# A change to a kernel

A Trainium2 kernel in Tile for eight cores. Each change is traced through the code before it is run; then its result is given, and at the end why.

## The inputs

From the reference program:

~~~python
kernel_name = 'mk_adj_ffn_d1_adj_r2_de0d4d'
~~~

The reference program's inputs, by name, type and shape, before any split over the cores:

~~~text
x: bfloat16 [4096, 128]
adj: bfloat16 [4096, 4096]
L0_gnn_neigh_W: bfloat16 [128, 128]
L0_gnn_lin_W: bfloat16 [128, 256]
L0_ffn_ln1_w: bfloat16 [128]
L0_ffn_ln2_w: bfloat16 [128]
L0_ffn_wq: bfloat16 [128, 128]
L0_ffn_wk: bfloat16 [64, 128]
L0_ffn_wv: bfloat16 [64, 128]
L0_ffn_wo: bfloat16 [128, 128]
L0_ffn_router_w: bfloat16 [8, 128]
L0_ffn_w1: bfloat16 [8, 341, 128]
L0_ffn_w2: bfloat16 [8, 128, 341]
L0_ffn_w3: bfloat16 [8, 341, 128]
~~~

## The kernel

This version passes the check below. Parts that the changes do not touch are left out, as marked.

~~~python
import numpy as np
from contextlib import ExitStack
import concourse.bass as bass
import concourse.tile as tile
from concourse import mybir
from concourse.masks import make_identity
BF = mybir.dt.bfloat16
F32 = mybir.dt.float32
FR = mybir.dt.float32r
I32 = mybir.dt.int32
ACTF = mybir.ActivationFunctionType
OP = mybir.AluOpType
AX = mybir.AxisListType
N = 4096
C = 128
NT = 512
HD = 32
NE = 8
HID = 341
GROUPS = [list(range(8))]
SUB = [(0, 114), (114, 114), (228, 113)]
def input_shard_spec():
    return {}
def _tables():
# ... lines 25 to 29 left out
    for r in range(8):
        cs[r, :, 0, :] = np.tile(cos[r::8].T, (4, 1))
        cs[r, :, 1, :] = np.tile(sin[r::8].T, (4, 1))
# ... lines 33 to 40 left out
def kernel(tc, ins, outs):
# ... lines 42 to 48 left out
    def rsqrt_ops(pool, v, n, tag):
        y = pool.tile([128, n], F32, tag=tag + "y", name=tag + "y")
        h = pool.tile([128, n], F32, tag=tag + "h", name=tag + "h")
        t = pool.tile([128, n], F32, tag=tag + "t", name=tag + "t")
        eng = nc.vector
        ops = [
            lambda: eng.tensor_scalar(h[:], v, -0.5, None, op0=OP.mult),
            lambda: eng.tensor_scalar(y[:].bitcast(I32), v.bitcast(I32), -0.5, float(0x5F3759DF), op0=OP.mult, op1=OP.add),
        ]
        for _ in range(2):
            ops += [
                lambda: eng.tensor_tensor(t[:], y[:], y[:], op=OP.mult),
                lambda: eng.tensor_tensor(t[:], t[:], h[:], op=OP.mult),
                lambda: eng.scalar_tensor_tensor(y[:], t[:], 1.5, y[:], op0=OP.add, op1=OP.mult),
            ]
        return y, ops
    def rsqrt(pool, v, n, tag):
        y, ops = rsqrt_ops(pool, v, n, tag)
        for f in ops:
            f()
        return y
    def rsqrt_pool(pool, v, n, tag):
        y = pool.tile([128, n], F32, tag=tag + "y", name=tag + "y")
        h = pool.tile([128, n], F32, tag=tag + "h", name=tag + "h")
        t = pool.tile([128, n], F32, tag=tag + "t", name=tag + "t")
# ... lines 74 to 76 left out
        for _ in range(2):
# ... lines 78 to 82 left out
    with ExitStack() as es:
        cp = es.enter_context(tc.sbuf_pool(name="const", bufs=1))
        wk_ = es.enter_context(tc.sbuf_pool(name="work", bufs=2))
        ident = cp.tile([128, 128], BF, name="ident")
        ident32 = cp.tile([128, 128], F32, name="ident32")
        fold = cp.tile([128, 64], BF, name="fold")
        maskf = cp.tile([128, 19], F32, name="maskf")
        ln1 = cp.tile([128, 1], BF, name="ln1")
        ln2 = cp.tile([128, 1], BF, name="ln2")
        ln1f = cp.tile([128, 1], F32, name="ln1f")
        ln2f = cp.tile([128, 1], F32, name="ln2f")
        W1T = cp.tile([128, NE * HID + 1], BF, name="W1T")
        W3T = cp.tile([128, NE * HID + 1], BF, name="W3T")
        W2T = cp.tile([114, 24, C], BF, name="W2T")
        adjw = cp.tile([128, 512], BF, name="adjw")
        WoA = cp.tile([64, 4, 130], F32, name="WoA")
        RwT = cp.tile([128, 8], F32, name="RwT")
        Qst = cp.tile([97, 4, 2, 304], FR, name="Qst")
        snd = [cp.tile([128, 384], FR, name=f"snd{i}") for i in range(2)]
        x1 = cp.tile([128, 4, C], F32, name="x1")
        xnr = cp.tile([128, 4, C], F32, name="xnr")
        KG = [cp.tile([128, 8, 384], FR, name="KG")] * 2
# ... lines 105 to 107 left out
        nw = gpe.tile([128, C], BF, name="nw")
        lw = gpe.tile([128, 2 * C], BF, name="lw")
        wq = gpe.tile([128, C], BF, name="wq")
        wkv = gpe.tile([128, C], BF, name="wkv")
        wo = gpe.tile([128, C], BF, name="wo")
        rw = gpe.tile([8, C], BF, name="rw")
        xo = gpe.tile([128, 4, C], BF, name="xo")
        WqT = gpe.tile([128, 2, C], FR, name="WqT")
        WkT = gpe.tile([128, 2, C], FR, name="WkT")
        WvT = gpe.tile([128, C], FR, name="WvT")
        L1T = gpe.tile([128, C], F32, name="L1T")
        L2T = gpe.tile([128, C], F32, name="L2T")
        nwc = gpe.tile([128, C], F32, name="nwc")
        MM = gpe.tile([128, 129], F32, name="MM")
        cs = gpe.tile([128, 2, NT], F32, name="cs")
        w1n = gpe.tile([128, 22, C], BF, name="w1n")
        w3n = gpe.tile([128, 22, C], BF, name="w3n")
        w2n = gpe.tile([128, NE, HID + 1], BF, name="w2n")
        xzf = gpe.tile([128, 4, C], F32, name="xzf")
        fo = gpe.tile([128, 4, C], F32, name="fo")
        foS = gpe.tile([128, 4, C], FR, name="foS")
        foT = gpe.tile([128, 4, C], F32, name="foT")
        fA = gae.tile([128, 32, C], FR, name="fA")
        adj_t = [gae.tile([128, N], BF, name=f"adj{b}") for b in range(4)]
# ... lines 132 to 136 left out
        def load_adj(b):
            for hf in range(2):
                nc.sync.dma_start(
                    out=adj_t[b][:, 2048 * hf:2048 * hf + 2048],
                    in_=adjv[bass.ds(pid, 1), b, :, 2048 * hf:2048 * hf + 2048].rearrange("o p j -> (o p) j"))
# ... lines 142 to 150 left out
        gate = gpe.tile([1, 4], F32, name="gate")
        nwl = gpe.tile([128, 1], F32, name="nwl")
# ... lines 153 to 156 left out
        chk = cp.tile([128, 20], F32, name="chk")
        ones1 = cp.tile([128, 1], F32, name="ones1")
        flag = cp.tile([1, 1], I32, name="flag")
# ... lines 160 to 168 left out
        st = gpe.tile([128, 4, 6], F32, name="st")
# ... lines 170 to 172 left out
        dm = gpe.tile([128, 4], F32, name="dm")
        mean = gpe.tile([128, 4], F32, name="mean")
        var = gpe.tile([128, 4], F32, name="var")
# ... lines 176 to 210 left out
        bankf = [lambda: ppe.tile([128, 512], F32, tag="mi", name="mi", bufs=3),
                 lambda: ppe.tile([128, 1024], BF, tag="tr", name="tr", bufs=3)]
        def bank():
            return bankf[0]()
        def trbank():
            return bankf[1]()
        ats = {}
        nev = [0]
        def T(P, g, i):
            if i == 0:
                ats[P, g] = gae.tile([128, 8, 2, 128], FR, tag="at", name="at", bufs=5)
# ... lines 222 to 228 left out
            if P == 0 and nev[0] % 2 == 1:
                nc.vector.tensor_copy(at[:, :, i, :], src)
            else:
                nc.scalar.copy(at[:, :, i, :], src)
            nev[0] += 1
        pAs = {}
        def M(P, g):
            if g == 0:
                pAs[P] = ppe.tile([128, 512], F32, tag="A", name="pA", bufs=2)
            at = ats.pop((P, g))
            for m in range(8):
                k = 8 * g + m
                nc.tensor.matmul(pAs[P][:, 0:256], lhsT=fA[:, k, :], rhs=at[:, m].rearrange("p i t -> p (i t)"),
                                 start=(k == 0), stop=(k == 31))
        def smalls1():
            p = trbank()
            nc.tensor.transpose(p[:, 0:128], lw[:, 0:128], ident[:])
            nc.tensor.transpose(p[:, 128:256], lw[:, 128:256], ident[:])
            nc.scalar.copy(L1T[:], p[:, 0:128])
            nc.scalar.copy(L2T[:], p[:, 128:256])
            pm = bank()
            nc.tensor.matmul(pm[:, 0:128], lhsT=nwc[:], rhs=L2T[:], start=True, stop=True)
            nc.scalar.copy(MM[:, 0:128], pm[:, 0:128])
# ... lines 252 to 268 left out
        def smalls3():
            p = trbank()
            nc.tensor.transpose(p[:, 0:128], wo[:], ident[:])
            nc.tensor.transpose(p[0:128, 128:136], rw[:], ident[0:8, 0:8])
            for h in range(4):
                nc.scalar.copy(WoA[0:32, h, 0:128], p[32 * h:32 * h + 32, 0:128])
            nc.scalar.copy(RwT[:], p[:, 128:136])
        def ownf1():
            p = bank()
            for b in range(4):
                nc.tensor.transpose(p[:, 128 * b:128 * b + 128], fo[:, b, :], ident32[:])
            nc.scalar.copy(foT[:].rearrange("p b c -> p (b c)"), p[:])
        def ownf2():
            pz = bank()
            for b in range(4):
                nc.tensor.matmul(pz[:, 128 * b:128 * b + 128], lhsT=foT[:, b, :], rhs=L1T[:], start=True, stop=True)
            nc.vector.tensor_tensor(xzf[:].rearrange("p b c -> p (b c)"), xo[:].rearrange("p b c -> p (b c)"), pz[:], op=OP.add)
        ATs = {}
        def evac_A(P):
            ATs[P] = wk_.tile([128, 2, 128], F32, tag="AT", name="AT")
            nc.vector.tensor_copy(ATs[P][:].rearrange("p i t -> p (i t)"), pAs.pop(P)[:, 0:256])
        xnf = {}
        def chain(P, qfirst):
            bs = (2 * P, 2 * P + 1)
            AT = ATs[P]
# ... lines 294 to 297 left out
            rd = wk_.tile([128, 2], F32, tag="rd", name="rd")
            nc.vector.tensor_scalar(rd[:], pzv[:, :, 128], 1.0, None, op0=OP.add)
            nc.vector.reciprocal(rd[:], rd[:])
            s6 = wk_.tile([128, 2, 6], F32, tag="s6", name="s6")
            mv = wk_.tile([128, 2, 2], F32, tag="mv", name="mv")
            va = wk_.tile([128, 2, 2], F32, tag="va", name="va")
# ... lines 304 to 310 left out
            nc.vector.tensor_scalar(va[:, 1, :], mv[:, :, 1], 1.0 + 1e-6, 1e-11, op0=OP.mult, op1=OP.add)
            yield
            r2, ops = rsqrt_ops(wk_, va[:].rearrange("p a b -> p (a b)"), 4, "rb")
            hb = wk_.tile([128, 2, C], F32, tag="hb", name="hb")
            for i, b in enumerate(bs):
                ops.append(lambda i=i, b=b: nc.vector.tensor_scalar(hb[:, i, :], x1[:, b, :], mv[:, i, 0:1], r2[:, 2 + i:3 + i],
                                                                    op0=OP.subtract, op1=OP.mult))
            if P == 0:
                for f in ops:
                    f()
            else:
                for f in ops:
                    f()
                    yield
            def xn():
                for i, b in enumerate(bs):
                    nc.gpsimd.tensor_scalar(xnr[:, b, :], x1[:, b, :], mv[:, i, 0:1], r2[:, i:i + 1], op0=OP.subtract, op1=OP.mult)
            xnf[P] = xn
            yield
            p = bank()
            for i in range(2):
                nc.tensor.transpose(p[:, 128 * i:128 * i + 128], hb[:, i, :], ident32[:])
            hT = wk_.tile([128, 2, 256], FR, tag="hT", name="hT")
# ... lines 334 to 336 left out
            def proj(dst, w):
                for l in range(2):
                    nc.tensor.matmul(dst, lhsT=w, rhs=hT[:, l, :], start=(l == 0), stop=(l == 1))
            yield
            tb = slice(256 * P, 256 * P + 256)
            def kpart():
# ... lines 343 to 350 left out
                t1 = wk_.tile([128, 256], F32, tag="t1", name="t1", bufs=1)
                t2 = wk_.tile([128, 256], F32, tag="t2", name="t2", bufs=1)
                nc.vector.tensor_tensor(t1[:], pkv[:, 0, :], cs[:, 0, tb], op=OP.mult)
                nc.vector.tensor_tensor(t2[:], pkv[:, 1, :], cs[:, 1, tb], op=OP.mult)
                (nc.scalar.copy if P == 0 else nc.vector.tensor_copy)(sv, pv[:, 0:256])
                nc.vector.tensor_tensor(sd, t1[:], t2[:], op=OP.add)
                nc.vector.tensor_tensor(t1[:], t1[:], t2[:], op=OP.add)
# ... lines 358 to 361 left out
            def qpart():
# ... lines 363 to 366 left out
                q1 = wk_.tile([128, 256], F32, tag="q1", name="q1", bufs=1)
                q2 = wk_.tile([128, 256], F32, tag="q2", name="q2", bufs=1)
                qh = wk_.tile([128, 256], FR, tag="qh", name="qh", bufs=1)
                yield
                nc.vector.tensor_tensor(q1[:], pqv[:, 0, :], cs[:, 0, tb], op=OP.mult)
                yield
                nc.vector.tensor_tensor(q2[:], pqv[:, 1, :], cs[:, 1, tb], op=OP.mult)
                yield
                nc.vector.tensor_tensor(q1[:], q1[:], q2[:], op=OP.add)
                yield
                nc.vector.tensor_copy(qh[:], q1[:])
                for h in range(4):
                    hs = slice(32 * h, 32 * h + 32)
                    if P == 0:
                        nc.scalar.copy(Qst[0:32, h, P, 0:256], qh[hs, :].bitcast(F32))
                        nc.gpsimd.tensor_copy(Qst[32:64, h, P, 0:256], qh[hs, :].bitcast(F32))
                    else:
                        for k in range(2):
                            nc.sync.dma_start(out=Qst[32 * k:32 * k + 32, h, P, 0:256].bitcast(F32), in_=qh[hs, :].bitcast(F32))
                yield
                for h in range(4):
                    hs = slice(32 * h, 32 * h + 32)
                    nc.vector.tensor_tensor(Qst[64:96, h, P, 0:256], q1[hs, :], qh[hs, :].bitcast(F32), op=OP.subtract)
                    yield
            for f in ((qpart, kpart) if qfirst else (kpart, qpart)):
                r = f()
                if r is not None:
                    yield from r
                else:
                    yield
        wprep = []
        wcopy = [nc.scalar.copy]
        for (t, TT) in ((w1n, W1T), (w3n, W3T)):
            for g in range(3):
                def f(t=t, TT=TT, g=g):
                    nk = min(8, 22 - 8 * g)
                    pw = trbank()
                    for m in range(nk):
                        nc.tensor.transpose(pw[:, 124 * m:124 * m + 124], t[0:124, 8 * g + m, :], ident[0:124, 0:124])
                    dst = TT[:, 0:NE * HID].rearrange("c (p k) -> c k p", k=22)[:, 8 * g:8 * g + nk, :]
                    wcopy[0](dst, pw[:, 0:124 * nk].rearrange("c (k p) -> c k p", p=124))
                wprep.append(f)
        for g in range(3):
            def f(g=g):
                pw = trbank()
                for m in range(8):
                    u = 8 * g + m
                    e, j = divmod(u, 3)
                    o, n = SUB[j]
                    nc.tensor.transpose(pw[0:114, 128 * m:128 * m + 128], w2n[:, e, o:o + 114], ident[:])
                wcopy[0](W2T[:, 8 * g:8 * g + 8, :].rearrange("p a b -> p (a b)"), pw[0:114, :])
            wprep.append(f)
        def gather(i):
            with tc.collective(replica_groups=GROUPS, shared_outs=[KG[i][:]], sems=1) as cc:
                (recv,) = cc.sems
                inc = cc.remote_dma_broadcast_einops(KG[i][:], snd[i][:], remote_sem=recv,
                                                     repeat="R p f -> S p R f")
                cc.wait_inc(recv, inc, acquire=[KG[i][:]])
# ... lines 425 to 430 left out
            T(0, g, 1)
        ownf1()
        smalls2()
        M(0, 0)
        M(0, 1)
        M(0, 2)
        T(1, 0, 0)
        M(0, 3)
        evac_A(0)
        ownf2()
        T(1, 1, 0)
        ch = chain(0, False)
        next(ch)
        next(ch)
        T(1, 2, 0)
        T(1, 3, 0)
        T(1, 0, 1)
        T(1, 1, 1)
        M(1, 0)
        next(ch)
        T(1, 2, 1)
        next(ch)
        M(1, 1)
        T(1, 3, 1)
        gather(0)
        next(ch)
        xnf[0]()
        smalls3()
        M(1, 2)
        M(1, 3)
        man.__exit__(None, None, None)
        man = tc.manual_schedule(engines={mybir.EngineType.PE, mybir.EngineType.DVE, mybir.EngineType.Activation,
                                          mybir.EngineType.Pool})
        man.__enter__()
        for _ in range(4):
            next(ch)
        evac_A(1)
        next(ch)
        next(ch)
        pp.__exit__(None, None, None)
        ga.__exit__(None, None, None)
        ap_ = es.enter_context(tc.sbuf_pool(name="att", bufs=1, side="right", reuse_waits="tile"))
        Vst = ap_.tile([128, 32, 2, 64], FR, name="Vst")
        KV = ap_.tile([97, 2, 32, 128], FR, name="KV")
        VR = ap_.tile([128, 16, 128], BF, name="VR")
        nc.gpsimd.memset(Vst[:, :, :, 32:64].bitcast(F32), 1.0)
        def relayout(i, c0, c1, e0, e1):
            for g in range(2):
                kvcopy(i, g, c0, c1, e0, e1)
        def kvcopy(i, g, c0, c1, e0, e1):
            src = KG[i][:, :, 0:256].rearrange("p r (c i) -> p c r i", i=16)
            kd = KV[:, g, 16 * i:16 * i + 16, :].rearrange("p c (r i) -> p c r i", i=16)
            e0(kd[0:64, c0:c1], src[64 * g:64 * g + 64, c0:c1])
            e1(kd[64:96, c0:c1], src[64 * g:64 * g + 32, c0:c1])
        def vlayout(i, eng):
            vs = KG[i][:, :, 256:384].bitcast(BF).rearrange("p r (c i) -> p c r i", i=16)
            vd = VR[:].rearrange("p c (r i) -> p c r i", i=16)
            eng(vd, vs)
        al = es.enter_context(tc.sbuf_pool(name="attL", bufs=1, reuse_waits="tile"))
        every = [al.tile([128, 2, 8, C], BF, name=f"every{i}") for i in range(2)]
        scale = float(1.0 / np.sqrt(np.float32(HD)))
        acc = [al.tile([128, 2, C], F32, name=f"acc{i}") for i in range(2)]
        acp = [al.tile([128, 2, C], F32, name=f"acp{i}") for i in range(2)]
        flatT = [al.tile([128, 256], BF, name=f"flatT{i}") for i in range(2)]
        wgt = [al.tile([128, 2, 8], F32, name=f"wgt{i}") for i in range(2)]
        olT = [al.tile([64, 4, 256], F32, name=f"olT{i}") for i in range(2)]
        msks = [al.tile([128, 2, 8], F32, name=f"msk{i}") for i in range(2)]
        lgs = [al.tile([128, 2, 8], F32, name=f"lg{i}") for i in range(2)]
        x2s = [al.tile([128, 2, C], F32, name=f"x2{i}") for i in range(2)]
        def post_z(hf, b, alloc):
            x2 = x2s[hf]
            rl = chk[:, 8 * hf:8 * hf + 8].rearrange("p (b h) -> p b h", b=2)
            if True:
                for g in range(2):
                    z = alloc[0]()
                    zv = z[:].rearrange("p (i w) -> p i w", i=2)
                    for i in range(2):
                        h = 2 * g + i
                        nc.tensor.matmul(zv[:, i, 0:129], lhsT=olT[hf][:, h, 128 * b:128 * b + 128], rhs=WoA[:, h, 0:129],
                                         start=True, stop=True)
                    nc.vector.reciprocal(rl[:, b, 2 * g:2 * g + 2], zv[:, :, 128])
                    for i in range(2):
                        h = 2 * g + i
                        nc.vector.scalar_tensor_tensor(x2[:, b, :], zv[:, i, 0:128], rl[:, b, h:h + 1],
                                                       xnr[:, 2 * hf + b, :] if h == 0 else x2[:, b, :], op0=OP.mult, op1=OP.add)
            yield
        def post(hf, alloc, tanh):
            bs = slice(2 * hf, 2 * hf + 2)
            x2 = x2s[hf]
            if not tanh:
                nc.gpsimd.tensor_tensor(acc[hf][:], x1[:, bs, :], x2[:], op=OP.add)
            sq = wk_.tile([128, 2, C], F32, tag="sq", name="sq", bufs=1)
            ssq = chk[:, 16 + 2 * hf:18 + 2 * hf]
            if tanh:
                for b in range(2):
                    nc.scalar.activation(sq[:, b, :], x2[:, b, :], ACTF.Square, accum_out=ssq[:, b:b + 1])
                yield
                nc.gpsimd.tensor_scalar(ssq, ssq, 1.0 / 128, 1e-6, op0=OP.mult, op1=OP.add)
                rr = rsqrt_pool(wk_, ssq, 2, "rc")
                nc.gpsimd.tensor_tensor(acc[hf][:], x1[:, bs, :], x2[:], op=OP.add)
                yield
            else:
                for b in range(2):
                    nc.vector.scalar_tensor_tensor(sq[:, b, :], x2[:, b, :], 1.0, x2[:, b, :], op0=OP.mult, op1=OP.mult,
                                                   accum_out=ssq[:, b:b + 1])
                nc.vector.tensor_scalar(ssq, ssq, 1.0 / 128, 1e-6, op0=OP.mult, op1=OP.add)
                rr = rsqrt(wk_, ssq, 2, "rc")
            fl = wk_.tile([128, 2, C], F32, tag="fl", name="fl", bufs=1)
            for b in range(2):
                nc.vector.tensor_scalar(fl[:, b, :], x2[:, b, :], rr[:, b:b + 1], None, op0=OP.mult)
            done = checks.pop()() if checks and tanh else None
            for _ in range(1 if tanh else 4):
                yield
            pf = alloc[0]()
            for b in range(2):
                nc.tensor.transpose(pf[:, 128 * b:128 * b + 128], fl[:, b, :], ident32[:])
            fT = wk_.tile([128, 256], F32, tag="fT", name="fT", bufs=1)
            nc.vector.tensor_scalar(fT[:], pf[:, 0:256], ln2f[:, 0:1], None, op0=OP.mult)
            (nc.gpsimd if tanh else nc.vector).tensor_copy(flatT[hf][:], fT[:])
            if done:
                done()
            yield
            pl = alloc[0]()
            plv = pl[:, 0:16].rearrange("p (b e) -> p b e", b=2)
            for b in range(2):
                nc.tensor.matmul(plv[:, b, :], lhsT=fT[:, 128 * b:128 * b + 128], rhs=RwT[:], start=True, stop=True)
            mx = wk_.tile([128, 2], F32, tag="mx", name="mx")
            lg = lgs[hf]
            t8 = wk_.tile([128, 2, 8], F32, tag="t8", name="t8")
            bc = lambda t: t.unsqueeze(2).to_broadcast([128, 2, 8])
            nc.vector.tensor_reduce(mx[:], plv, axis=AX.X, op=OP.max)
            if tanh:
                yield
            nc.vector.tensor_tensor(lg[:], plv, bc(mx[:]), op=OP.subtract)
            yield "logits"
            msk = msks[hf]
            th = wk_.tile([128, 2, 8], F32, tag="th", name="th")
            nc.scalar.activation(th[:], lg[:], ACTF.Tanh if tanh else ACTF.Exp, scale=0.5 if tanh else 1.0)
            for b in range(2):
                nc.vector.max(t8[:, b, :], lg[:, b, :])
            nc.vector.tensor_tensor(msk[:], lg[:], t8[:, :, 1:2].to_broadcast([128, 2, 8]), op=OP.is_ge)
            if tanh:
                yield
            nu = wk_.tile([128, 2, 8], F32, tag="nu", name="nu")
            zs = wk_.tile([128, 2], F32, tag="zs", name="zs")
            den = wk_.tile([128, 2], F32, tag="den", name="den")
            ops = []
            if tanh:
                ops += [
                    lambda: nc.vector.tensor_scalar(nu[:], th[:], -1.0, 1.0, op0=OP.mult, op1=OP.add),
                    lambda: nc.vector.reciprocal(nu[:], nu[:]),
                    lambda: nc.vector.scalar_tensor_tensor(th[:], th[:], 1.0, nu[:], op0=OP.add, op1=OP.mult),
                ]
            ops += [
                lambda: nc.vector.tensor_reduce(zs[:], th[:], axis=AX.X, op=OP.add),
                lambda: nc.vector.tensor_tensor(th[:], th[:], msk[:], op=OP.mult),
                lambda: nc.vector.tensor_reduce(den[:], th[:], axis=AX.X, op=OP.add),
                lambda: nc.vector.scalar_tensor_tensor(den[:], zs[:], 1e-9, den[:], op0=OP.mult, op1=OP.add),
                lambda: nc.vector.reciprocal(den[:], den[:]),
                lambda: nc.vector.tensor_tensor(wgt[hf][:], th[:], bc(den[:]), op=OP.mult),
            ]
            for f in ops:
                f()
                if tanh:
                    yield
            yield
        posts = []
        checks = []
        alloc = [None]
        def step_posts():
            if posts:
                if next(posts[0], 1) == 1:
                    posts.pop(0)
        with tc.psum_pool(name="psS", bufs=2, reuse_waits="tile") as pp:
            O = [[None, None], [None, None]]
            Ov = [[None, None], [None, None]]
            def open_O(q):
                for g in range(2):
                    O[g][q] = pp.tile([128, 512], F32, tag=f"O{g}{q}", name=f"O{g}{q}", bufs=1)
                    Ov[g][q] = O[g][q][0:64, :].rearrange("p (h t) -> p h t", h=2)
            def mbank(tags):
                n_ = [0]
                def f(dt=F32):
                    n_[0] ^= 1
                    return pp.tile([128, 512 if dt == F32 else 1024], dt, tag=tags[n_[0]], name="xb", bufs=1)
                return f
            early, late = mbank(("O01", "O11")), mbank(("O00", "O10"))
            alloc[0] = late
            bankf[:] = [early, lambda: early(BF)]
            def keep_warm(n):
                S = pp.tile([128, 2, 512], F32, tag="S", name="Sw")
                for k in range(n):
                    nc.tensor.matmul(S[:, k % 2, :], lhsT=ident[:], rhs=adjw[:], start=True, stop=True)
            def vprep(i, eng):
                for hf in range(2):
                    pv = late()
                    pv8 = pv[:].rearrange("p (c w) -> p c w", c=8)
                    for c in range(8):
                        nc.tensor.matmul(pv8[:, c, :], lhsT=VR[:, 8 * hf + c, :], rhs=fold[:], start=True, stop=True)
                    c0 = 16 * i + 8 * hf
                    eng(Vst[:, c0:c0 + 8, :, 0:32], pv8.rearrange("p c (g d) -> p c g d", g=2))
            def diag(hf):
                b = 16 * hf
                cm = [(b + c, 2) for c in range(0, 8, 2)] + [(b + c, 4) for c in range(8, 16, 4)]
                return [(hf, c, m, g) for (c, m) in cm for g in range(2)]
            sch = {2: 1, 3: 4, 4: 5}
            items = diag(0)
            nA = len(items)
            items += [(1, c, 2, g) for c in range(0, 16, 2) for g in range(2)]
            items += diag(1)
            def span(hf, c):
                lo = max(0, c - 16 * hf) * 16
                return lo, 256 - lo
            def emit_S(it):
                hf, c0, m, g = it
                S = pp.tile([128, 2, 512], F32, tag="S", name="S")
                Sv = S[:].rearrange("p a w -> p (a w)").rearrange("p (d h w) -> p d h w", d=m, h=2)
                for d in range(m):
                    lo, _ = span(hf, c0 + d)
                    n = span(hf, c0)[1]
                    nc.tensor.matmul(Sv[:, d, :, 0:n], lhsT=KV[0:96, g, c0 + d, :], rhs=Qst[0:96, 2 * g:2 * g + 2, hf, lo:lo + n],
                                     start=True, stop=True)
                return Sv
            def emit_exp(it, Sv):
                hf, c0, m, g = it
                n = span(hf, c0)[1]
                P = al.tile([128, 1024], FR, tag="P", name="P", bufs=4)
                Pv = P[:].rearrange("p (d h w) -> p d h w", d=m, h=2)
                nc.scalar.activation(Pv[:, :, :, 0:n].rearrange("p d h w -> p (d h) w"),
                                     Sv[:, :, :, 0:n].rearrange("p d h w -> p (d h) w"), ACTF.Exp, scale=scale)
                if hf == 0:
                    Pd = Pv[:, :, :, 0:16].rearrange("p d h w -> p (d h) w")
                    nc.gpsimd.tensor_tensor(Pd, Pd.bitcast(F32), maskf[:, 0:16].unsqueeze(1).to_broadcast([128, 2 * m, 16]), op=OP.mult)
                elif c0 >= 16 * hf:
                    mask_P(Pv, m)
                return Pv
            def mask_P(Pv, m):
                Pd = Pv[:, :, :, 0:16].rearrange("p d h w -> p (d h) w")
                nc.vector.scalar_tensor_tensor(Pd, Pd.bitcast(F32), 1e30, maskf[:, 0:16].unsqueeze(1).to_broadcast([128, 2 * m, 16]),
                                               op0=OP.min, op1=OP.mult)
            def emit_PV(it, Pv):
                hf, c0, m, g = it
                for d in range(m):
                    c = c0 + d
                    lo, n = span(hf, c)
                    nc.tensor.matmul(Ov[g][hf][:, :, lo:256], lhsT=Vst[:, c, g, :], rhs=Pv[:, d, :, 0:n],
                                     start=(c == 0), stop=(c == 16 * hf + 15), skip_group_check=True)
            def evac_ol(q, j0, j1, act=False):
                for g in range(2):
                    (nc.scalar.copy if act and g else nc.vector.tensor_copy)(olT[q][:, 2 * g:2 * g + 2, j0:j1], Ov[g][q][:, :, j0:j1])
            cv, ca, cg = nc.vector.tensor_copy, nc.scalar.copy, nc.gpsimd.tensor_copy
            bankf[:] = [late, lambda: late(BF)]
            bankf[:] = [early, lambda: early(BF)]
            ch1 = chain(1, True)
            next(ch1)
            bankf[:] = [late, lambda: late(BF)]
            wprep.pop(0)()
            wprep.pop(0)()
            keep_warm(5)
            next(ch)
# ... lines 691 to 693 left out
            next(ch)
            bankf[:] = [early, lambda: early(BF)]
            S_ = {0: emit_S(items[0])}
            for _ in range(11):
# ... lines 698 to 707 left out
            for i, it in enumerate(items):
                if i == nA:
# ... lines 710 to 714 left out
                    open_O(1)
                    bankf[:] = [late, lambda: late(BF)]
                Pv = emit_exp(it, S_.pop(i))
                if i in sch:
                    for _ in range(sch[i]):
# ... lines 720 to 724 left out
                if i == nA + 9:
                    vprep(1, nc.vector.tensor_copy)
                if i + 2 < len(items):
                    S_[i + 2] = emit_S(items[i + 2])
                if i > 0:
# ... lines 730 to 737 left out
                elif i > nA + 6 and i % 2 == 0 and wprep:
                    wprep.pop(0)()
                else:
                    step_posts()
            while wprep:
                wprep.pop(0)()
            while posts:
                step_posts()
# ... lines 746 to 748 left out
            warm = al.tile([114, 512], BF, tag="sa", name="warm", bufs=3)
            nc.scalar.activation(warm[0:1, 0:1], prevP[0:1, 0, 0, 0:1].bitcast(F32), ACTF.Silu)
            emit_PV(items[-1], prevP)
            evac_ol(1, 128, 256, True)
        res = cp.tile([128, 4, C], BF, name="res")
        ov = out.rearrange("(b p r) c -> p b r c", b=4, p=128, r=8)
        with tc.psum_pool(name="psM", bufs=6, reuse_waits="tile") as pp:
            def ab():
                return pp.tile([128, 512], F32, tag="ab", name="ab")
            alloc[0] = ab
            ybs = {}
            def W2(hf, u, hh, k):
                e, j = divmod(u, 3)
                n = SUB[j][1]
                if j == 0:
                    ybs[e] = pp.tile([128, 512], F32, tag="y", name="yb", bufs=2)
                yb = ybs[e]
                for b in range(2):
                    nc.tensor.matmul(yb[:, 128 * b:128 * b + 128], lhsT=hh[0:n, k, 128 * b:128 * b + 128],
                                     rhs=W2T[0:n, u, :], start=(j == 0 and b == 0), stop=(j == 2),
                                     skip_group_check=True)
                if j == 2:
                    if e == NE - 1:
                        for b in range(2):
                            nc.vector.scalar_tensor_tensor(res[:, 2 * hf + b, :], yb[:, 128 * b:128 * b + 128], wgt[hf][:, b, e:e + 1],
                                                           acc[hf][:, b, :], op0=OP.mult, op1=OP.add)
                    elif e in on_dve[hf]:
                        for b in range(2):
                            nc.vector.scalar_tensor_tensor(acc[hf][:, b, :], yb[:, 128 * b:128 * b + 128], wgt[hf][:, b, e:e + 1],
                                                           acc[hf][:, b, :], op0=OP.mult, op1=OP.add)
                        if e == 5:
                            nc.gpsimd.tensor_tensor(acc[hf][:], acc[hf][:], acp[hf][:], op=OP.add)
                    else:
                        def scale_y():
                            ysc = acp[hf] if e == 0 else al.tile([128, 2, C], F32, tag="ysc", name="ysc", bufs=3)
                            for b in range(2):
                                nc.scalar.activation(ysc[:, b, :], yb[:, 128 * b:128 * b + 128], ACTF.Identity, scale=wgt[hf][:, b, e:e + 1])
                            if e > 0:
                                nc.gpsimd.tensor_tensor(acp[hf][:], acp[hf][:], ysc[:], op=OP.add)
                        later.append(scale_y)
                        if e == 4:
                            later.pop()()
            on_dve = ((5, 6), (5, 6))
            later = []
            def moe(hf):
                pend = []
                def w2_pair(p):
                    W2(hf, p[0], p[1], 0)
                    W2(hf, p[0] + 1, p[1], 1)
                for pr_ in range(12):
                    if hf == 0 and pr_ == 7:
                        next(p1[0])
                    last = pr_ == 11
                    pa, pb = ab(), ab()
                    pav = pa[0:114].rearrange("p (k t) -> p k t", k=2)
                    pbv = pb[0:114].rearrange("p (k t) -> p k t", k=2)
                    order = [(0, k) for k in range(2)] + [(1, k) for k in range(2)]
                    if last:
                        order = [(i, k) for k in range(2) for i in range(2)]
                    for (i, k) in order:
                        e, j = divmod(2 * pr_ + k, 3)
                        ho = e * HID + SUB[j][0]
                        nc.tensor.matmul((pav, pbv)[i][:, k, :], lhsT=(W1T, W3T)[i][:, ho:ho + 114], rhs=flatT[hf][:],
                                         start=True, stop=True)
                    sa = al.tile([114, 512], BF, tag="sa", name="sa", bufs=3)
                    hh = al.tile([114, 2, 256], BF, tag="hh", name="hh", bufs=4)
                    pieces = [slice(0, 256), slice(256, 512)] if last else [slice(0, 512)]
                    hv = hh[:].rearrange("p k t -> p (k t)")
                    for sl in pieces:
                        nc.scalar.activation(sa[:, sl], pa[0:114, sl], ACTF.Silu)
                    while later:
                        later.pop(0)()
                    if hf == 0 and pr_ == 3:
                        p1.append(post(1, alloc, True))
                        next(p1[0])
                    if hf == 0 and pr_ == 9:
                        next(p1[0])
                    if hf == 1:
                        for _ in range(3):
                            next(p1[0], None)
                    for sl in pieces:
                        nc.vector.tensor_tensor(hv[:, sl], sa[:, sl], pb[0:114, sl], op=OP.mult)
                    if hf == 0 and pr_ == 1:
                        for _ in post_z(1, 1, alloc):
                            pass
                    if hf == 0 and pr_ == 3:
                        next(p1[0])
                    if hf == 0 and pr_ == 10:
                        bads.append(nc.values_load(flag[0:1, 0:1], min_val=0, max_val=2560))
                    if hf == 0 and last:
                        next(p1[0])
                        assert next(p1[0]) == "logits"
                    pend.append((2 * pr_, hh))
                    if len(pend) > 2:
                        w2_pair(pend.pop(0))
                for p in pend:
                    w2_pair(p)
            def check_flag():
                g1 = wk_.tile([128, 20], F32, tag="g1", name="g1")
                ct = wk_.tile([128, 1], F32, tag="ct", name="ct")
                nc.vector.tensor_scalar(g1[:], chk[:], 1e-33, None, op0=OP.is_ge)
                nc.vector.scalar_tensor_tensor(g1[:], chk[:], 1e30, g1[:], op0=OP.is_le, op1=OP.mult, accum_out=ct[:])
                def total():
                    pc = ab()
                    nc.tensor.matmul(pc[0:1, 0:1], lhsT=ct[:], rhs=ones1[:], start=True, stop=True)
                    nc.vector.tensor_copy(flag[:], pc[0:1, 0:1])
                return total
            def true_max_rows():
                ki = al.tile([128, 1024], I32, tag="P", name="ki", bufs=4)
                kneg = [al.tile([128, 1024], F32, tag="P", name="kneg", bufs=4)]
                thr = wk_.tile([128, 4], F32, tag="thr", name="thr")
                nc.gpsimd.memset(KV[96:97].bitcast(F32), 1.0)
                nc.gpsimd.iota(ki[:], pattern=[[128, 8], [1, 8], [8, 16]], base=0, channel_multiplier=0)
                nc.vector.tensor_copy(kneg[0][:], ki[:])
                nc.vector.tensor_scalar(kneg[0][:], kneg[0][:], -0.5, -1e30, op0=OP.add, op1=OP.mult)
                nc.vector.tensor_scalar(thr[:, 0:1], maskf[:, 18:19], 1e30, None, op0=OP.mult)
                with tc.For_i(0, 4, 1) as h:
                    for b in range(4):
                        ng = 2 * b + 2
                        qs = slice(128 * (b % 2), 128 * (b % 2) + 128)
                        mxg = wk_.tile([128, 8], F32, tag="mxg", name="mxg")
                        qc = WkT[0:96, 1, :]
                        nc.gpsimd.tensor_copy(qc, Qst[0:96, bass.ds(h, 1), b // 2, qs].rearrange("p o t -> p (o t)"))
                        for q in range(ng):
                            S = ab()
                            nc.tensor.matmul(S[:], lhsT=qc,
                                             rhs=KV[0:96, bass.ds(h // 2, 1), 4 * q:4 * q + 4, :].rearrange("p o c k -> p (o c k)"),
                                             start=True, stop=True)
                            if q >= 2 * b:
                                o = 512 * (q - 2 * b)
                                Sm = al.tile([128, 1024], F32, tag="P", name="Sm", bufs=4)
                                nc.vector.scalar_tensor_tensor(Sm[:, 0:512], kneg[0][:, o:o + 512], thr[:, 0:1], S[:],
                                                               op0=OP.add, op1=OP.min)
                                nc.vector.tensor_reduce(mxg[:, q:q + 1], Sm[:, 0:512], axis=AX.X, op=OP.max)
                            else:
                                nc.vector.tensor_reduce(mxg[:, q:q + 1], S[:], axis=AX.X, op=OP.max)
                        mxr = wk_.tile([128, 1], F32, tag="mxr", name="mxr")
                        nc.vector.tensor_reduce(mxr[:], mxg[:, 0:ng], axis=AX.X, op=OP.max)
                        pr = ab()
                        nc.tensor.matmul(pr[0:1, 0:128], lhsT=mxr[:], rhs=ident32[:], start=True, stop=True)
                        nc.vector.tensor_scalar(Qst[96:97, bass.ds(h, 1), b // 2, qs].rearrange("p o t -> p (o t)"),
                                                pr[0:1, 0:128], -1.0, None, op0=OP.mult)
            def safe_attention():
                wi = al.tile([128, 1024], I32, tag="P", name="wi", bufs=4)
                W = al.tile([128, 1024], F32, tag="P", name="W", bufs=4)
                nc.gpsimd.iota(wi[:], pattern=[[8, 1024]], base=-4096, channel_multiplier=0)
                nc.vector.tensor_copy(W[:], wi[:])
                nc.vector.tensor_scalar(W[:], W[:], maskf[:, 17:18], None, op0=OP.is_ge)
                z64 = WkT[:, 0, 0:64]
                nc.gpsimd.memset(z64.bitcast(F32), 0.0)
                Oa = [[ab() for _ in range(2)] for _ in range(2)]
                for g in range(2):
                    for hf in range(2):
                        Ov[g][hf] = Oa[g][hf][0:64, :].rearrange("p (h t) -> p h t", h=2)
                def flush(first):
                    for g in range(2):
                        for hf in range(2):
                            nc.tensor.matmul(Oa[g][hf][0:64, :], lhsT=z64[0:96, :], rhs=KV[0:96, 0, 0:4, :].rearrange("p c k -> p (c k)"),
                                             start=first, stop=not first, skip_group_check=True)
                flush(True)
                with tc.For_i(0, 32, 1) as c:
                    kc = WqT[0:97]
# ... lines 911 to 913 left out
                    for hf in range(2):
                        for g in range(2):
                            P = al.tile([128, 1024], FR, tag="P", name="P2", bufs=4)
                            Pv = P[:, 0:512].rearrange("p (h w) -> p h w", h=2)
                            S = pp.tile([128, 512], F32, tag="y", name="S2", bufs=2)
                            Sv = S[:].rearrange("p (h w) -> p h w", h=2)
                            nc.tensor.matmul(Sv[:], lhsT=kc[:, g, :], rhs=Qst[:, 2 * g:2 * g + 2, hf, 0:256], start=True, stop=True)
                            nc.scalar.activation(P[:, 0:512], S[:], ACTF.Exp, scale=scale)
                            nc.vector.scalar_tensor_tensor(
                                Pv, Pv.bitcast(F32), 1e30,
                                W[:, bass.ds(512 + 256 * hf - 16 * c, 256)].unsqueeze(1).to_broadcast([128, 2, 256]),
                                op0=OP.min, op1=OP.mult)
                            nc.tensor.matmul(Ov[g][hf][:], lhsT=vc[:, g, :], rhs=Pv, start=False, stop=False, skip_group_check=True)
                flush(False)
                for hf in range(2):
                    evac_ol(hf, 0, 256)
            def safe_z():
                for hf in range(2):
                    nc.gpsimd.tensor_copy(x2s[hf][:], xnr[:, 2 * hf:2 * hf + 2, :])
                with tc.For_i(0, 4, 1) as h:
                    for hf in range(2):
                        oc = wk_.tile([128, 256], F32, tag="fT", name="oc", bufs=1)
# ... lines 936 to 941 left out
                        rl = wk_.tile([128, 2], F32, tag="mx", name="rl")
                        nc.vector.reciprocal(rl[:], zv[:, :, 128])
                        for b in range(2):
                            nc.vector.scalar_tensor_tensor(x2s[hf][:, b, :], zv[:, b, 0:128], rl[:, b:b + 1], x2s[hf][:, b, :],
                                                           op0=OP.mult, op1=OP.add)
            def safe_moe():
                with tc.For_i(0, NE, 1) as e:
                    y = pp.tile([128, 512], F32, tag="y", name="ys", bufs=2)
                    for j in range(3):
# ... lines 951 to 955 left out
                        sa = al.tile([114, 512], BF, tag="sa", name="sa", bufs=3)
                        nc.scalar.activation(sa[0:n, 0:256], pab[0][0:n, 0:256], ACTF.Silu)
                        hh = al.tile([114, 2, 256], BF, tag="hh", name="hh", bufs=4)
                        nc.vector.tensor_tensor(hh[0:n, 0, :], sa[0:n, 0:256], pab[1][0:n, 0:256], op=OP.mult)
# ... lines 960 to 968 left out
            for hf in range(2):
# ... lines 970 to 975 left out
                if hf == 0:
                    assert not checks
                    with tc.If(bads[0] < 2560, preferred_fallthrough_block=False):
# ... lines 979 to 989 left out
                        warm = al.tile([114, 512], BF, tag="sa", name="warm", bufs=3)
                        nc.scalar.activation(warm[0:1, 0:1], ones1[0:1, :], ACTF.Silu)
                with tc.collective(replica_groups=GROUPS, shared_outs=[every[hf][:]], sems=1) as cc:
                    (recv,) = cc.sems
# ... lines 994 to 1003 left out
~~~

## The check

Each version is built for the chip and then run in the instruction-level simulator with its race detector on. The run must end, and the outputs must be finite and agree with the reference within bounds. A version can fail by a data race, a semaphore race, a deadlock, NaN or inf, wrong values, a read of memory that it has not written, or a refusal by the build. The simulator fills memory that was never written with NaN and refuses most reads of bytes that still belong to an earlier tile. Tile gives a tile its slot at its first write; tiles of one tag take their slots in the order in which the code first writes them, while other ready work may be reordered; a deadlock over slots is found when the kernel is built.

## Change 1, to the kernel above

~~~diff
--- before.py
+++ after.py
@@ -495,6 +495,7 @@
         wgt = [al.tile([128, 2, 8], F32, name=f"wgt{i}") for i in range(2)]
         olT = [al.tile([64, 4, 256], F32, name=f"olT{i}") for i in range(2)]
         msks = [al.tile([128, 2, 8], F32, name=f"msk{i}") for i in range(2)]
+        ths = [al.tile([128, 2, 8], F32, name=f"th{i}") for i in range(2)]
         lgs = [al.tile([128, 2, 8], F32, name=f"lg{i}") for i in range(2)]
         x2s = [al.tile([128, 2, C], F32, name=f"x2{i}") for i in range(2)]
         def post_z(hf, b, alloc):
@@ -562,25 +563,21 @@
             if tanh:
                 yield
             nc.vector.tensor_tensor(lg[:], plv, bc(mx[:]), op=OP.subtract)
+            th = ths[hf]
+            nc.scalar.activation(th[:], lg[:], ACTF.Tanh if tanh else ACTF.Exp, scale=0.5 if tanh else 1.0)
             yield "logits"
             msk = msks[hf]
-            th = wk_.tile([128, 2, 8], F32, tag="th", name="th")
-            nc.scalar.activation(th[:], lg[:], ACTF.Tanh if tanh else ACTF.Exp, scale=0.5 if tanh else 1.0)
-            for b in range(2):
-                nc.vector.max(t8[:, b, :], lg[:, b, :])
-            nc.vector.tensor_tensor(msk[:], lg[:], t8[:, :, 1:2].to_broadcast([128, 2, 8]), op=OP.is_ge)
-            if tanh:
-                yield
             nu = wk_.tile([128, 2, 8], F32, tag="nu", name="nu")
             zs = wk_.tile([128, 2], F32, tag="zs", name="zs")
             den = wk_.tile([128, 2], F32, tag="den", name="den")
-            ops = []
-            if tanh:
-                ops += [
-                    lambda: nc.vector.tensor_scalar(nu[:], th[:], -1.0, 1.0, op0=OP.mult, op1=OP.add),
-                    lambda: nc.vector.reciprocal(nu[:], nu[:]),
-                    lambda: nc.vector.scalar_tensor_tensor(th[:], th[:], 1.0, nu[:], op0=OP.add, op1=OP.mult),
-                ]
+            t8s = [lambda b=b: nc.vector.max(t8[:, b, :], lg[:, b, :]) for b in range(2)]
+            mks = [lambda: nc.vector.tensor_tensor(msk[:], lg[:], t8[:, :, 1:2].to_broadcast([128, 2, 8]), op=OP.is_ge)]
+            to_exp = [
+                lambda: nc.vector.tensor_scalar(nu[:], th[:], -1.0, 1.0, op0=OP.mult, op1=OP.add),
+                lambda: nc.vector.reciprocal(nu[:], nu[:]),
+                lambda: nc.vector.scalar_tensor_tensor(th[:], th[:], 1.0, nu[:], op0=OP.add, op1=OP.mult),
+            ]
+            ops = [f for p in zip(to_exp, t8s + mks) for f in p] if tanh else t8s + mks
             ops += [
                 lambda: nc.vector.tensor_reduce(zs[:], th[:], axis=AX.X, op=OP.add),
                 lambda: nc.vector.tensor_tensor(th[:], th[:], msk[:], op=OP.mult),
@@ -823,8 +820,10 @@
                         next(p1[0])
                     if hf == 0 and pr_ == 9:
                         next(p1[0])
+                    if len(pend) >= 2:
+                        w2_pair(pend.pop(0))
                     if hf == 1:
-                        for _ in range(3):
+                        for _ in range((9, 1, 1, 1, 1)[min(pr_, 4)]):
                             next(p1[0], None)
                     for sl in pieces:
                         nc.vector.tensor_tensor(hv[:, sl], sa[:, sl], pb[0:114, sl], op=OP.mult)
@@ -839,8 +838,6 @@
                         next(p1[0])
                         assert next(p1[0]) == "logits"
                     pend.append((2 * pr_, hh))
-                    if len(pend) > 2:
-                        w2_pair(pend.pop(0))
                 for p in pend:
                     w2_pair(p)
             def check_flag():
~~~

### Trace

1. The hunks in order.
- Hunk 1 adds `ths`, two F32 tiles `[128, 2, 8]` in pool `al` (bufs=1, names th0/th1): 64 bytes per partition each.
- Hunk 2, in `post`: `th` becomes `ths[hf]`. The Exp/Tanh moves ahead of `yield "logits"`, and the wk_ tag "th" goes. The two `max` and the `is_ge` become entries of `ops`, and for `tanh` they interleave with `to_exp`. The separate yield after `msk` disappears.
- Hunk 3, in `moe`: `w2_pair` moves ahead of the hf=1 post steps and the hh multiply, with `len(pend) >= 2`. For hf=1 the step count becomes 9,1,1,1,1...
- Hunk 4 deletes the old `len(pend) > 2` pop after the append.

2. Space and names. `al` gains 128 bytes per partition, and wk_ loses a tag of 2 × 64 bytes. The names th0/th1 match no other printed name in `al` (msk0, lg0, x20, sa, hh, P, ysc), and the names in `lgs` and `msks` are built the same way. Dropping tag "th" leaves "rbh", "rch", "thr" alone, since they are different tags.

3. Is `th` written before it is read? The writer is `nc.scalar.activation(th[:], lg[:], ...)`, right after the DVE subtract that writes all of `lg`. It covers all 128 × 2 × 8 elements. Its first reader is `to_exp[0]` for tanh, or the `zs` reduce for the Exp form, both emitted after `yield "logits"`. Tile draws the ACT→DVE semaphore for this read-after-write. ScalarE reads and writes SBUF here, so the operands are legal.

4. Do two posts share one `th`? hf=0 uses `ths[0]` and hf=1 uses `ths[1]`. Post(0) is complete once `while posts: step_posts()` is over, whereas post(1) starts in moe(0) at trip 3. Separate tiles, so no overwrite between them on the ordinary path.

5. Is the interleaved list complete and ordered? `t8s + mks` has three entries and `to_exp` has three, so `zip` drops none. The order is: nu=1-th; max b=0; reciprocal nu; max b=1; th=(th+1)*nu; msk; then zs, th*msk, den, den, reciprocal, wgt. `mks` reads both halves of `t8` after both `max` calls. `zs` reads `th` after the third conversion. `lambda b=b` fixes b at creation, and `msk`, `nu`, `t8` are bound before any call. The Exp form runs max, max, is_ge, then the six, which is the old arithmetic. Neighbouring DVE ops now alternate independent work. The Trainium skill's VectorE page warns that the pipeline drain alone does not make a same-engine read-after-write safe; the language leaves those waits to Tile, which tracks each of these accesses.

6. Yield counts up to "logits". With tanh the yields are: after Square, after the acc add, after fl, after flatT, after mx, then "logits": six, as before. In moe(0), trip 3 takes two, trip 7 one, trip 9 one, and trip 11 two, the last asserted equal to "logits". The new activation sits between the fifth and sixth yields, so the assertion still sees "logits".

7. Does `wgt[1]` come too late now? After "logits" each `next` runs one of 12 ops. Trip 0 runs ops 0 to 8, trip 1 op 9 (den stt), trip 2 op 10 (reciprocal), trip 3 op 11, which writes `wgt[1]`. The reader side: trip 2 pops pair 0 (u=0,1, no evacuation). Trip 3 pops pair 1, whose u=2 ends e=0, and this comes before the `next` in the same trip. That would be a read before the write if evacuated at once. But e=0 goes through `later.append(scale_y)`, and `while later` drains it in trip 4, after Silu. So the first read of `wgt[1]` is emitted one trip after its write. Trip 4 and later only run past the last yield and then return the default None.

8. The `pend` sequence. Old: at trip p, append then pop p-2 from p=2 on; 10 and 11 remain. New: trip 2 finds (0,1) and pops 0; trip 6 finds (4,5) and pops 4; trip 11 finds (9,10), pops 9 and appends 11, leaving 10 and 11. Every pair is issued once, in order. The popped hh was multiplied two trips earlier, so W2 reads filled data.

9. Slots of hh and sa. Before hv(p) is written, W2(p-2) is already emitted. hh(p) takes the slot of hh(p-4), whose W2 was emitted at trip p-2. Fewer live tiles than before, with four slots. Could an in-order engine wait on something later? W2(p-2) on PE needs hv(p-2); hv(p) needs Silu(p) and the PE matmuls of trip p, both ahead. No backward edge appears. In `sa`, three slots, the only reader is hv of the same trip.

10. PSUM tag "y", two slots. Yb for e+2 is first written at u=3e+6 and reuses the bank of e, which ended at u=3e+2, two pairs earlier. The drain of `later` precedes `w2_pair` in each trip, both before and after the change, so e=0 (pair 1, trip 3) is drained at trip 4 and e=2 (pair 3) opens at trip 5. e=4 evacuates immediately; 5 and 6 go on DVE; so the tail pairs 10 and 11 need no drain. Banks: 6 "ab" plus 2 "y" makes 8. Pa and pb keep their readers in the same trip, and W2 takes no "ab" tile.

11. Accumulation in the "y" bank: `start=(j == 0 and b == 0)` is unchanged, and other matmuls go to other banks, so moving W2 relative to the DVE multiply leaves the written bits alone.

12. Do `acc`/`acp` orders change? In moe(0), e=5 (pair 8) adds `acp` after e=4 at pair 7, as before. For hf=1, `acc[1]` was written at trip 3 of moe(0). The DVE additions for e=5 merely come ahead of hv in the stream.

13. The conditional branch. Its body is partly left out, as are parts of the safe helpers. Should it rerun post(1) in the Exp form, `ths[1]` would not hold a tanh for the resumed generator, where formerly `th` was recomputed from `lg`. Those lines cannot be judged, and the branch runs only when fewer than 2560 range checks succeed. The printed lines give no sign that the drawn inputs trip it.

14. Weighing. No certain fault was met. The riskiest new access is the read of `wgt[1]` for e=0, closed by `later.append(scale_y)` with its drain at trip 4, after the write at trip 3. Wrong values from the unseen rescue branch are a remote second. The forecast is that the version passes.

Verdict before the run: it passes the check (chance of passing: 88 in 100).

### Result

The version passed the check.

## Why change 1 passed

A near version deadlocked:

~~~text
concourse.bass_interp.DeadlockException: Deadlock detected!
Tile th_1849 (needed by I-1600, BassTileConditionalBlock from kernel.py::974) is waiting for a slot of tag 'th' (without tag= or offset=, a tile's tag is its name) of pool 'work' (bufs=2); only 1 of that tag's slots is held (by th_1579), but this control-flow block can't start until as many are free as its body uses.
If the tiles on a line above must be live at the same time, raise bufs= for their tag or give some of them another tag.
Core 0, ins I-1949, InstRemoteDMABroadcastHostgenTriggerAnt from kernel.py::990 deadlocked waiting for instruction I-1944, InstTensorCopy from kernel.py::985 to complete in instruction I-1949
[cut]
~~~

From that version to this one:

~~~diff
--- before.py
+++ after.py
@@ -496,4 +496,5 @@
         olT = [al.tile([64, 4, 256], F32, name=f"olT{i}") for i in range(2)]
         msks = [al.tile([128, 2, 8], F32, name=f"msk{i}") for i in range(2)]
+        ths = [al.tile([128, 2, 8], F32, name=f"th{i}") for i in range(2)]
         lgs = [al.tile([128, 2, 8], F32, name=f"lg{i}") for i in range(2)]
         x2s = [al.tile([128, 2, C], F32, name=f"x2{i}") for i in range(2)]
@@ -563,5 +564,5 @@
                 yield
             nc.vector.tensor_tensor(lg[:], plv, bc(mx[:]), op=OP.subtract)
-            th = wk_.tile([128, 2, 8], F32, tag="th", name="th")
+            th = ths[hf]
             nc.scalar.activation(th[:], lg[:], ACTF.Tanh if tanh else ACTF.Exp, scale=0.5 if tanh else 1.0)
             yield "logits"
~~~

The easiest place to break is the life of `th`. The activation now runs before `yield "logits"`, and `moe(0)` stops post(1) exactly there (`assert next(p1[0]) == "logits"`). The readers of `th` come from `moe(1)`, so `th` is live across `with tc.If(bads[0] < 2560, ...)`.

The line that keeps this right is `th = ths[hf]`: a `bufs=1` tile made once per half, so a conditional block needs no fresh slot for it. `lgs`, `msks` and `wgt` already worked this way.

The near version wrote `th = wk_.tile([128, 2, 8], F32, tag="th", name="th")` ahead of the yield. Its message says one of the two slots was held, by th_1579, and that the block cannot start until as many are free as its body uses. So the body needs two; likely it runs post for both halves, but its lines are left out. th_1579 is likely post(1)'s tile, released only by reads after the block: a cycle. The stuck remote broadcast, waiting for an InstTensorCopy, is likely fallout. The rule comes from the message. In the original kernel `th` was first written after the yield, hence after the block; `t8` still is, and `mx` is last read before the yield.

On a chip. No chip run of this version is shown, and a pass in the simulator leaves that open.

The trace in hindsight. The forecast was right. Step 7 recounts correctly: nine, one, one and one steps run the twelve ops, `wgt[1]` is written in trip 3, and e=0 is scaled in trip 4. The trace missed the main risk: step 2 saw that tag "th" leaves wk_ and step 4 that the halves have separate tiles, but neither asked what a pooled `th` would do across the If. Step 14 named `wgt[1]` instead. The result settles the slot and build doubts. It does not settle step 13: whether the branch rewrites `ths[1]` with Exp before the tanh form resumes rests on left-out lines, and no run shown says whether the branch was taken.

To carry over. When a first write moves ahead of a yield whose remaining reads follow a Tile If block, check whether that tile's tag still leaves as many free slots as the block's body uses, or whether the tile is a fixed one.
